# A change to a kernel

A Trainium2 kernel in Tile for eight cores. Each change is traced through the code before it is run; then its result is given, and at the end why.

## The inputs

From the reference program:

~~~python
kernel_name = 'mk_metaformer_d2_conv_nchw128_67af74'
~~~

The reference program's inputs, by name, type and shape, before any split over the cores:

~~~text
x: bfloat16 [4, 128, 128, 128]
L0_conv_w_off: bfloat16 [18, 128, 3, 3]
L0_conv_w_conv: bfloat16 [128, 128, 3, 3]
L0_ffn_router_w: bfloat16 [128, 8]
L0_ffn_router_b: bfloat16 [8]
L0_ffn_expert_w: bfloat16 [8, 128, 128]
L0_ffn_expert_b: bfloat16 [8, 128]
L1_conv_alphas: bfloat16 [128, 128]
L1_conv_betas: bfloat16 [128, 128]
L1_ffn_gate_w: bfloat16 [64, 128]
L1_ffn_gate_b: bfloat16 [64]
L1_ffn_weight1: bfloat16 [64, 129, 512]
L1_ffn_weight2: bfloat16 [64, 513, 128]
~~~

## The kernel

This version passes the check below. Parts that the changes do not touch are left out, as marked.

~~~python
# ... lines 1 to 3 stand in the diff
from concourse import mybir
from concourse.libnrt import ArmIdentity, get_dma_mask_from_physical
F32 = mybir.dt.float32
F16 = mybir.dt.float16
BF16 = mybir.dt.bfloat16
ALU = mybir.AluOpType
ACT = mybir.ActivationFunctionType
AX = mybir.AxisListType
_STAGE = 4
NB = 9
NJ = 11
GW = 132
XW = 136
def input_shard_spec():
    ex = ("core_a", "core_b", "hbm")
    return {"L1_ffn_weight1": (ex, None, None), "L1_ffn_weight2": (ex, None, None)}
def kernel(tc, ins, outs):
    nc = tc.nc
    es = ExitStack()
    with es:
        _body(tc, nc, ins, outs, es)
def _affine_eq(nc, t, base, pattern, cm, fill):
    nc.gpsimd.affine_select(out=t, in_=t, compare_op=ALU.not_equal, fill=fill,
                            base=base, pattern=pattern, channel_multiplier=cm)
def _body(tc, nc, ins, outs, es):
    out = outs[0]
    x = ins["x"]
    pid = nc.partition_id()
    half = nc.snap(pid % 2) if hasattr(nc, "snap") else pid % 2
# ... lines 33 to 306 stand in the diff
    PSUM = bass.MemoryType.PSUM
    def stats(pool, psx, psv, src, n, eps):
        xc = psx.tile([128, 512], F32, name="xc_ps")
        nc.tensor.matmul(xc[:, 0:n], cmat[:], src, start=True, stop=True)
        sq = pool.tile([128, 512], BF16, name="sq")
        nc.scalar.activation(out=sq[:, 0:n], in_=xc[:, 0:n], func=ACT.Square)
        return xc, sq
    x2 = big.tile([128, 65 * 128], F16, name="x2", tag="B")
    with ExitStack() as ph:
        cw = ph.enter_context(tc.tile_pool(name="cw", bufs=1))
        CE = cw.tile([128, 8, 128], F16, name="CE")
        CR = cw.tile([128, 8], F16, name="CR")
        rb8 = cw.tile([128, 8], F32, name="rb8")
        bsel = cw.tile([104, 13, 128], F16, name="bsel")
        wgt8 = cw.tile([128, 8], F32, name="wgt8")
        with tc.tile_pool(name="ml", bufs=1) as ml, tc.tile_pool(name="mlp", bufs=2, space=PSUM) as mlp:
            er = ml.tile([128, 8, 128], BF16, name="er")
            nc.sync.dma_start(out=er[:], in_=ins["L0_ffn_expert_w"][:, :, :].rearrange("e d c -> d e c"))
            rr = ml.tile([128, 8], BF16, name="rr")
            nc.sync.dma_start(out=rr[:], in_=ins["L0_ffn_router_w"][:, :])
            rbr = ml.tile([128, 8], BF16, name="rbr")
            nc.sync.dma_start(out=rbr[:], in_=ins["L0_ffn_router_b"][:].partition_broadcast(128))
            nc.vector.tensor_copy(out=rb8[:], in_=rbr[:])
            for hh in range(2):
                p = mlp.tile([128, 4, 128], F32, name="p")
                nc.tensor.matmul(p[:], cmat[:], er[:, 4 * hh:4 * hh + 4, :], start=True, stop=True)
                nc.vector.tensor_copy(out=CE[:, 4 * hh:4 * hh + 4, :], in_=p[:])
            p = mlp.tile([128, 8], F32, name="p")
            nc.tensor.matmul(p[:], cmat[:], rr[:], start=True, stop=True)
            nc.vector.tensor_copy(out=CR[:], in_=p[:])
            eb = ml.tile([104, 128], BF16, name="eb")
            for t in range(13):
                nc.sync.dma_start(out=eb[8 * t:8 * t + 8, :], in_=ins["L0_ffn_expert_b"][:, :])
            nc.vector.tensor_copy(out=bsel[:], in_=eb[:].unsqueeze(1).to_broadcast([104, 13, 128]))
            nc.gpsimd.affine_select(out=bsel[:], in_=bsel[:], compare_op=ALU.is_ge, fill=0.0, base=0,
                                    pattern=[[-8, 13], [0, 128]], channel_multiplier=1)
            nc.gpsimd.affine_select(out=bsel[:], in_=bsel[:], compare_op=ALU.is_ge, fill=0.0, base=7,
                                    pattern=[[8, 13], [0, 128]], channel_multiplier=-1)
            nc.gpsimd.iota(wgt8[:], pattern=[[-1, 8]], base=8, channel_multiplier=0,
                           allow_small_or_imprecise_dtypes=True)
        wk = ph.enter_context(tc.tile_pool(name="mwk", bufs=2))
        ps_x = ph.enter_context(tc.tile_pool(name="mps_x", bufs=1, space=PSUM))
        ps_v = ph.enter_context(tc.tile_pool(name="mps_v", bufs=1, space=PSUM))
        ps_e = ph.enter_context(tc.tile_pool(name="mps_e", bufs=2, space=PSUM))
        ps_a = ph.enter_context(tc.tile_pool(name="mps_a", bufs=2, space=PSUM))
        for bt in range(5):
            T = 13
            c0b = bt * T * 128
            sm = ps_v.tile([128, T, 9], F32, name="sm")
            for q in range(4):
                nt = 4 if q < 3 else 1
                src = x1[:, c0b + 512 * q:c0b + 512 * q + 128 * nt]
                xc, sq = stats(wk, ps_x, None, src, 128 * nt, 1)
                for t in range(nt):
                    tt = 4 * q + t
                    nc.tensor.matmul(sm[:, tt, 0:1], sq[:, 128 * t:128 * t + 128], ones[:], start=True, stop=True)
                    nc.tensor.matmul(sm[:, tt, 1:9], x1[:, c0b + 128 * tt:c0b + 128 * tt + 128], CR[:], start=True, stop=True)
            rs = wk.tile([128, T, 1], F32, name="rs")
            nc.scalar.activation(out=rs[:], in_=sm[:, :, 0:1], func=ACT.Ln, bias=epsc[:, 1:2])
            nc.scalar.activation(out=rs[:], in_=rs[:], func=ACT.Exp, scale=-0.5)
            lo = wk.tile([128, T, 8], F32, name="lo")
            rbc = rs[:].to_broadcast([128, T, 8])
            wbc = wgt8[:].unsqueeze(1).to_broadcast([128, T, 8])
            nc.vector.tensor_tensor(out=lo[:], in0=sm[:, :, 1:9], in1=rbc, op=ALU.mult)
            nc.vector.tensor_tensor(out=lo[:], in0=lo[:], in1=rb8[:].unsqueeze(1).to_broadcast([128, T, 8]), op=ALU.add)
            m1 = wk.tile([128, T, 1], F32, name="m1")
            nc.vector.tensor_reduce(out=m1[:], in_=lo[:], axis=AX.X, op=ALU.max)
            lc = wk.tile([128, T, 8], F32, name="lc")
            nc.vector.tensor_tensor(out=lc[:], in0=lo[:], in1=m1[:].to_broadcast([128, T, 8]), op=ALU.subtract)
            oh = []
            cur = lc
            for r in range(2):
                mx = wk.tile([128, T, 1], F32, name=f"mx{r}")
                if r == 1:
                    nc.vector.tensor_reduce(out=mx[:], in_=cur[:], axis=AX.X, op=ALU.max)
                eq = wk.tile([128, T, 8], F32, name=f"eq{r}")
                if r == 0:
                    nc.vector.scalar_tensor_tensor(out=eq[:], in0=cur[:], scalar=0.0, in1=wbc, op0=ALU.is_equal, op1=ALU.mult)
                else:
                    nc.vector.tensor_tensor(out=eq[:], in0=cur[:], in1=mx[:].to_broadcast([128, T, 8]), op=ALU.is_equal)
                    nc.vector.tensor_tensor(out=eq[:], in0=eq[:], in1=wbc, op=ALU.mult)
                wm = wk.tile([128, T, 1], F32, name=f"wm{r}")
                nc.vector.tensor_reduce(out=wm[:], in_=eq[:], axis=AX.X, op=ALU.max)
                o = wk.tile([128, T, 8], F32, name=f"oh{r}")
                nc.vector.tensor_tensor(out=o[:], in0=eq[:], in1=wm[:].to_broadcast([128, T, 8]), op=ALU.is_equal)
                oh.append(o)
                if r == 0:
                    l2 = wk.tile([128, T, 8], F32, name="l2")
                    nc.vector.scalar_tensor_tensor(out=l2[:], in0=o[:], scalar=-1e30, in1=lc[:], op0=ALU.mult, op1=ALU.add)
                    cur = l2
            e2 = wk.tile([128, T, 1], F32, name="e2")
            nc.scalar.activation(out=e2[:], in_=mx[:], func=ACT.Exp)
            den = wk.tile([128, T, 1], F32, name="den")
            nc.vector.tensor_scalar(out=den[:], in0=e2[:], scalar1=1.0, scalar2=None, op0=ALU.add)
            nc.vector.reciprocal(out=den[:], in_=den[:])
            ga = wk.tile([128, T, 8], F32, name="ga")
            nc.vector.tensor_tensor(out=ga[:], in0=oh[1][:], in1=e2[:].to_broadcast([128, T, 8]), op=ALU.mult)
            nc.vector.tensor_tensor(out=ga[:], in0=ga[:], in1=oh[0][:], op=ALU.add)
            nc.vector.tensor_tensor(out=ga[:], in0=ga[:], in1=den[:].to_broadcast([128, T, 8]), op=ALU.mult)
            g16 = wk.tile([128, T, 8], F16, name="g16")
            nc.vector.tensor_copy(out=g16[:], in_=ga[:])
            gs = wk.tile([128, T, 8], F32, name="gs")
            nc.vector.tensor_tensor(out=gs[:], in0=ga[:], in1=rbc, op=ALU.mult)
            gtp = ps_x.tile([104, 128], F16, name="xc_ps")
            nc.tensor.transpose(gtp[:], g16[:].rearrange("p t e -> p (t e)"), ident[:])
            gt = wk.tile([104, 128], F16, name="gt")
            nc.scalar.copy(out=gt[:], in_=gtp[:])
            for q in range(4):
                nt = 4 if q < 3 else 1
                cc0 = c0b + 512 * q
                acc = ps_a.tile([128, 512], F32, name="acc")
                nc.tensor.matmul(acc[:, 0:128 * nt], ident[:], x1[:, cc0:cc0 + 128 * nt], start=True, stop=False)
                for t in range(nt):
                    tt = 4 * q + t
                    ep = ps_e.tile([128, 8, 128], F32, name="ep")
                    xt = x1[:, cc0 + 128 * t:cc0 + 128 * t + 128]
                    for hh in range(2):
                        nc.tensor.matmul(ep[:, 4 * hh:4 * hh + 4, :], xt, CE[:, 4 * hh:4 * hh + 4, :], start=True, stop=True)
                    Y = wk.tile([128, 8, 128], F16, name="Y")
                    nc.vector.tensor_tensor(out=Y[:], in0=ep[:], in1=gs[:, tt, :].unsqueeze(2).to_broadcast([128, 8, 128]),
                                            op=ALU.mult)
                    for e in range(8):
                        nc.tensor.matmul(acc[:, 128 * t:128 * t + 128], Y[:, e, :], ident[:], start=False, stop=False)
                    nc.tensor.matmul(acc[:, 128 * t:128 * t + 128], bsel[:, tt, :], gt[:], start=False, stop=(t == nt - 1))
                nc.scalar.copy(out=x2[:, cc0:cc0 + 128 * nt], in_=acc[:, 0:128 * nt])
    if _STAGE == 2:
        _gather(tc, nc, x2[:, 0:8192], out)
        return
    def ln_chunk(wk, ps_x, ps_v, ps_r, src, n, eps, dst):
        nt = n // 128
        xc, sq = stats(wk, ps_x, None, src, n, eps)
        xcs = wk.tile([128, 512], F16, name="xcs")
        nc.vector.tensor_copy(out=xcs[:, 0:n], in_=xc[:, 0:n])
        vp = ps_v.tile([128, 4], F32, name="vp")
        for t in range(nt):
            nc.tensor.matmul(vp[:, t:t + 1], sq[:, 128 * t:128 * t + 128], ones[:], start=True, stop=True)
        rs = wk.tile([128, 4], F32, name="rs")
        nc.scalar.activation(out=rs[:, 0:nt], in_=vp[:, 0:nt], func=ACT.Ln, bias=epsc[:, eps:eps + 1])
        r16 = wk.tile([128, 4], F16, name="r16")
        nc.scalar.activation(out=r16[:, 0:nt], in_=rs[:, 0:nt], func=ACT.Exp, scale=-0.5)
        rb = ps_r.tile([128, 512], F32, name="rb")
        for t in range(nt):
            nc.tensor.matmul(rb[:, 128 * t:128 * t + 128], r16[:, t:t + 1].to_broadcast([128, 128]), ident[:],
                             start=True, stop=True)
        dst(rb, xcs, nt)
    x3 = big.tile([128, 8192], F16, name="x3", tag="A")
    with ExitStack() as ph:
        wk = ph.enter_context(tc.tile_pool(name="cwk", bufs=2))
        zp = ph.enter_context(tc.tile_pool(name="czp", bufs=1))
        ps_x = ph.enter_context(tc.tile_pool(name="cps_x", bufs=2, space=PSUM))
        ps_v = ph.enter_context(tc.tile_pool(name="cps_v", bufs=1, space=PSUM))
        ps_r = ph.enter_context(tc.tile_pool(name="cps_r", bufs=2, space=PSUM))
        ps_o = ph.enter_context(tc.tile_pool(name="cps_o", bufs=2, space=PSUM))
        alr = zp.tile([128, 128], BF16, name="alr")
        nc.sync.dma_start(out=alr[:], in_=ins["L1_conv_alphas"][:, :])
# ... lines 462 to 465 left out
        nc.tensor.transpose(atp[:], al16[:], ident[:])
        nc.vector.tensor_copy(out=alT[:], in_=atp[:])
        zr = zp.tile([128, 64, 129], F16, name="zr")
        for q in range(16):
            l0 = 64 - 4 * q - 3
            def dst(rb, xcs, nt, l0=l0):
                for i in range(4):
                    nc.vector.tensor_tensor(
                        out=zr[:, 64 - l0 - i, 1:129],
                        in0=rb[:, 128 * i:128 * i + 128][:, ::-1],
                        in1=xcs[:, 128 * i:128 * i + 128][:, ::-1], op=ALU.mult)
            ln_chunk(wk, ps_x, ps_v, ps_r, x2[:, l0 * 128:l0 * 128 + 512], 512, 0, dst)
            op = ps_o.tile([128, 4, 128], F32, name="o_ps")
            nc.tensor.matmul(op[:], ident[:], x2[:, 512 * q:512 * q + 512], start=True, stop=False)
            nc.tensor.matmul(op[:, :, 1:128], alT[:], zr[:, 4 * q:4 * q + 4, 1:128], start=False, stop=False)
            nc.tensor.matmul(op[:, :, 0:1], alT[:], zr[:, 4 * q:4 * q + 4, 128:129], start=False, stop=True)
            nc.scalar.copy(out=x3[:, 512 * q:512 * q + 512], in_=op[:].rearrange("p r w -> p (r w)"))
    if _STAGE == 3:
        _gather(tc, nc, x3[:], out)
        return
    fb = big.tile([128, 8192], BF16, name="fb", tag="B")
    with ExitStack() as ph:
        wk = ph.enter_context(tc.tile_pool(name="fwk", bufs=2))
        zp = ph.enter_context(tc.tile_pool(name="fzp", bufs=1))
        gwr = zp.tile([64, 128], BF16, name="gwr")
        nc.sync.dma_start(out=gwr[:], in_=ins["L1_ffn_gate_w"][:, :])
# ... lines 492 to 494 left out
        for h in range(2):
            nc.sync.dma_start(out=gbr[64 * h:64 * h + 64, :], in_=ins["L1_ffn_gate_b"][:].unsqueeze(1))
# ... lines 497 to 499 left out
        nc.sync.dma_start(out=w1[:], in_=ins["L1_ffn_weight1"][:, 0:128, :].rearrange("e d h -> d e h"))
        w2 = zp.tile([128, 8, 4, 128], BF16, name="w2")
        for e in range(8):
            nc.sync.dma_start(out=w2[:, e], in_=ins["L1_ffn_weight2"][e, 0:512, :].rearrange("(m p) o -> p m o", p=128))
        b1r = zp.tile([32, 128], BF16, name="b1r")
        for e in range(8):
            nc.sync.dma_start(out=b1r[4 * e:4 * e + 4, :], in_=ins["L1_ffn_weight1"][e, 128, :].rearrange("(m p) -> m p", p=128))
# ... lines 507 to 509 left out
        nc.sync.dma_start(out=b2r[:], in_=ins["L1_ffn_weight2"][:, 512, :])
# ... lines 511 to 514 left out
        L = zp.tile([128, 4096], F32, name="Lg")
# ... lines 516 to 518 left out
        with ExitStack() as p1:
            ps_x = p1.enter_context(tc.tile_pool(name="fps_x", bufs=2, space=PSUM))
            ps_v = p1.enter_context(tc.tile_pool(name="fps_v", bufs=1, space=PSUM))
            ps_r = p1.enter_context(tc.tile_pool(name="fps_r", bufs=2, space=PSUM))
            ps_l = p1.enter_context(tc.tile_pool(name="fps_l", bufs=1, space=PSUM))
            ps_t = p1.enter_context(tc.tile_pool(name="fps_t", bufs=2, space=PSUM))
            tp = ps_t.tile([128, 64], F16, name="tp")
            nc.tensor.transpose(tp[:], gw16[:], ident[0:64, 0:64])
            nc.vector.tensor_copy(out=gwT[:], in_=tp[:])
            tp = ps_t.tile([128, 32], F16, name="tp")
            nc.tensor.transpose(tp[:], b116[:], ident[0:32, 0:32])
            nc.vector.tensor_copy(out=b1[:], in_=tp[:])
            tp = ps_t.tile([128, 8], F16, name="tp")
            nc.tensor.transpose(tp[:], b216[:], ident[0:8, 0:8])
            nc.vector.tensor_copy(out=b2[:], in_=tp[:])
            for q in range(8):
                lp = ps_l.tile([128, 512], F32, name="lp")
                for h in range(2):
                    cc0 = 4096 * h + 512 * q
                    def dst(rb, xcs, nt, cc0=cc0):
                        nc.vector.tensor_tensor(out=z3[:, cc0:cc0 + 512], in0=rb[:], in1=xcs[:], op=ALU.mult)
                    ln_chunk(wk, ps_x, ps_v, ps_r, x3[:, cc0:cc0 + 512], 512, 1, dst)
                    nc.tensor.matmul(lp[64 * h:64 * h + 64, :], gwT[:], z3[:, cc0:cc0 + 512], start=True, stop=True)
                    tp = ps_t.tile([128, 4, 128], F16, name="tp")
                    for t in range(4):
                        nc.tensor.transpose(tp[:, t, :], z3[:, cc0 + 128 * t:cc0 + 128 * t + 128], ident[:])
                    nc.scalar.copy(out=z3T[:, cc0 // 128:cc0 // 128 + 4, :], in_=tp[:])
                nc.scalar.activation(out=L[:, 512 * q:512 * q + 512], in_=lp[:], func=ACT.Identity, bias=gb[:, 0:1])
        pk = zp.tile([128, 9], F32, name="pk")
        nc.vector.max(out=pk[:, 0:8], in_=L[:])
        nm = zp.tile([128, 1], F32, name="nm")
        nc.vector.tensor_scalar(out=nm[:], in0=pk[:, 0:1], scalar1=-1.0, scalar2=None, op0=ALU.mult)
        E = zp.tile([128, 4096], F16, name="E")
        nc.scalar.activation(out=E[:], in_=L[:], func=ACT.Exp, bias=nm[:, 0:1], accum_out=pk[:, 8:9])
# ... lines 553 to 558 left out
        for h in range(2):
            pm = zp.tile([128, 2, 64], F32, name=f"perm{h}")
            nc.gpsimd.memset(pm[:], 0.0)
            _affine_eq(nc, pm[:], -64 * h, [[0, 2], [-1, 64]], 1, 1.0)
            perm.append(pm)
        mine = zp.tile([128, 2, 9], F32, name="mine")
        nc.vector.tensor_copy(out=mine[:], in_=allp[:, bass.ds(img * 2, 2), :])
# ... lines 566 to 569 left out
        with ExitStack() as p2:
            ps1 = p2.enter_context(tc.tile_pool(name="gps1", bufs=1, space=PSUM))
            ps2 = p2.enter_context(tc.tile_pool(name="gps2", bufs=2, space=PSUM))
            cp = ps1.tile([128, 2, 18], F32, name="cp")
            for h in range(2):
                nc.tensor.matmul(cp[:, h, :], perm[h][:].rearrange("p a b -> p (a b)"),
                                 mine[:].rearrange("p a b -> p (a b)"), start=True, stop=True)
            cand = zp.tile([128, 4, 9], F32, name="cand")
            nc.vector.tensor_copy(out=cand[:], in_=cp[:].rearrange("p h (g v) -> p (h g) v", v=9))
# ... lines 579 to 582 left out
            nc.scalar.activation(out=dm[:], in_=dm[:], func=ACT.Exp)
            nc.vector.tensor_tensor(out=dm[:], in0=dm[:], in1=cand[:, :, 8:9].rearrange("p g v -> p (g v)"), op=ALU.mult)
            Z = zp.tile([128, 1], F32, name="Z")
            nc.vector.tensor_reduce(out=Z[:], in_=dm[:], axis=AX.X, op=ALU.add)
# ... lines 587 to 589 left out
            nc.scalar.activation(out=f[:], in_=f[:], func=ACT.Exp)
            nc.vector.tensor_tensor(out=f[:], in0=f[:], in1=Z[:], op=ALU.mult)
            pp = ps1.tile([128, 64], F32, name="pp")
            for q in range(8):
                sl = slice(512 * q, 512 * q + 512)
                mk = wk.tile([128, 512], F32, name="mk")
                nc.vector.tensor_scalar(out=mk[:], in0=L[:, sl], scalar1=t8[:, 7:8], scalar2=f[:, 0:1],
                                        op0=ALU.is_ge, op1=ALU.mult)
                nc.vector.tensor_tensor(out=P[:, sl], in0=mk[:], in1=E[:, sl], op=ALU.mult)
                tp = ps2.tile([128, 4, 128], F16, name="tp2")
                for t in range(4):
                    nc.tensor.transpose(tp[:, t, :], P[:, 512 * q + 128 * t:512 * q + 128 * t + 128], ident[:])
                nc.scalar.copy(out=PT[:, 4 * q:4 * q + 4, :], in_=tp[:])
# ... lines 603 to 614 left out
            nc.vector.tensor_tensor(out=pl[:], in0=pv[:, 0], in1=pv[:, 1], op=ALU.add)
# ... lines 616 to 669 left out
def _gather(tc, nc, src, out):
    with tc.tile_pool(name="fin", bufs=1) as fin:
# ... lines 672 to 705 left out
~~~

## The check

Each version is built for the chip and then run in the instruction-level simulator with its race detector on. The run must end, and the outputs must be finite and agree with the reference within bounds. A version can fail by a data race, a semaphore race, a deadlock, NaN or inf, wrong values, a read of memory that it has not written, or a refusal by the build. The simulator fills memory that was never written with NaN and refuses most reads of bytes that still belong to an earlier tile. Tile gives a tile its slot at its first write; tiles of one tag take their slots in the order in which the code first writes them, while other ready work may be reordered; a deadlock over slots is found when the kernel is built.

## Change 1, to the kernel above

~~~diff
--- before.py
+++ after.py
@@ -1,3 +1,4 @@
+import heapq
 from contextlib import ExitStack
 import concourse.bass as bass
 import concourse.tile as tile
@@ -33,274 +34,295 @@
     img = nc.snap(pid // 2) if hasattr(nc, "snap") else pid // 2
     const = es.enter_context(tc.tile_pool(name="const", bufs=1))
     big = es.enter_context(tc.tile_pool(name="big", bufs=1))
+    PSUM = bass.MemoryType.PSUM
     nc.scalar.preload_act_table_set("natural_log_exp_and_others")
+    x1 = big.tile([128, 65 * 128], F16, name="x1", tag="A")
     ident = const.tile([128, 128], F16, name="ident")
-    nc.vector.memset(ident[:], 0.0)
-    _affine_eq(nc, ident[:], 0, [[-1, 128]], 1, 1.0)
     cmat = const.tile([128, 128], F16, name="cmat")
-    nc.vector.tensor_scalar(out=cmat[:], in0=ident[:], scalar1=-1.0 / 128, scalar2=None, op0=ALU.add)
     ones = const.tile([128, 1], BF16, name="ones")
-    nc.vector.memset(ones[:], 1.0 / 128)
-    hsel = const.tile([128, 2], F32, name="hsel")
-    nc.vector.memset(hsel[:, 0:1], 0.0)
-    nc.vector.memset(hsel[:, 1:2], 1.0)
-    hflag = const.tile([128, 1], F32, name="hflag")
-    nc.sync.dma_start(out=hflag[:], in_=hsel[:, bass.ds(half, 1)])
     epsc = const.tile([128, 2], F32, name="epsc")
-    nc.vector.memset(epsc[:, 0:1], 1e-6)
-    nc.vector.memset(epsc[:, 1:2], 1e-5)
-    argw = []
-    sel = []
-    for g, nt in ((0, 5), (1, 4)):
-        a = const.tile([21, nt, 24], F16, name=f"argw{g}")
-        v = const.tile([21, nt, 24], F16, name=f"argv{g}")
-        nc.gpsimd.iota(v[:, :, 0:8], pattern=[[0, nt], [-1, 8]], base=2, channel_multiplier=0,
-                       allow_small_or_imprecise_dtypes=True)
-        nc.gpsimd.iota(v[:, :, 8:24], pattern=[[0, nt], [-1, 16]], base=2, channel_multiplier=0,
-                       allow_small_or_imprecise_dtypes=True)
-        nc.gpsimd.affine_select(out=a[:], in_=v[:], compare_op=ALU.is_equal, fill=0.0, base=-20,
-                                pattern=[[0, nt], [0, 24]], channel_multiplier=1)
-        for (c0, c1, dd) in ((0, 8, 0), (8, 24, 1)):
-            n = c1 - c0
-            _affine_eq(nc, a[:, :, c0:c1], -(10 * g + dd), [[-2, nt], [0, n]], 1, 1.0)
-            _affine_eq(nc, a[:, :, c0:c1], -(18 + dd), [[0, nt], [0, n]], 1, 1.0)
-        argw.append(a)
-        s = const.tile([24 * nt, nt, 128], F16, name=f"sel{g}")
-        nc.vector.memset(s[:], 0.0)
-        _affine_eq(nc, s[:].rearrange("p t (a b) -> p t a b", b=16), 0, [[-24, nt], [-1, 8], [0, 16]], 1, 1.0)
-        _affine_eq(nc, s[:].rearrange("p t (a b) -> p t a b", b=16), -8, [[-24, nt], [0, 8], [-1, 16]], 1, 1.0)
-        sel.append(s)
-    woff = const.tile([128, 9, 18], F16, name="woff")
-    wcv = const.tile([128, 9, 128], F16, name="wcv")
-    with tc.tile_pool(name="wl", bufs=1) as wl, tc.tile_pool(name="wlp", bufs=2, space=bass.MemoryType.PSUM) as wlp:
-        wc_raw = wl.tile([128, 128 * 9], BF16, name="wc_raw")
-        nc.sync.dma_start(out=wc_raw[:], in_=ins["L0_conv_w_conv"][:, :, :, :].rearrange("o c a b -> o (c a b)"))
-        wo_raw = wl.tile([18, 128 * 9], BF16, name="wo_raw")
-        nc.sync.dma_start(out=wo_raw[:], in_=ins["L0_conv_w_off"][:, :, :, :].rearrange("o c a b -> o (c a b)"))
-        wc16 = wl.tile([128, 9, 128], F16, name="wc16")
-        nc.vector.tensor_copy(out=wc16[:], in_=wc_raw[:].rearrange("o (c k) -> o k c", k=9))
-        wo16 = wl.tile([18, 9, 128], F16, name="wo16")
-        nc.vector.tensor_copy(out=wo16[:], in_=wo_raw[:].rearrange("o (c k) -> o k c", k=9))
-        for k in range(9):
-            p = wlp.tile([128, 128], F16, name="wp")
-            nc.tensor.transpose(p[:], wc16[:, k, :], ident[:])
-            nc.vector.tensor_copy(out=wcv[:, k, :], in_=p[:])
-            p2 = wlp.tile([128, 18], F16, name="wp2")
-            nc.tensor.transpose(p2[:], wo16[:, k, :], ident[0:18, 0:18])
-            nc.vector.tensor_copy(out=woff[:, k, :], in_=p2[:])
-    x1 = big.tile([128, 65 * 128], F16, name="x1", tag="A")
     with ExitStack() as ph:
         xp = ph.enter_context(tc.tile_pool(name="xp", bufs=1))
-        PSUM = bass.MemoryType.PSUM
-        ps_s = ph.enter_context(tc.tile_pool(name="ps_s", bufs=2, space=bass.MemoryType.PSUM))
-        ps_g = ph.enter_context(tc.tile_pool(name="ps_g", bufs=2, space=bass.MemoryType.PSUM))
-        ps_m = ph.enter_context(tc.tile_pool(name="ps_m", bufs=2, space=bass.MemoryType.PSUM))
-        ocs = []
-        for s in range(2):
-            oc = xp.tile([21, 36, GW], F16, name=f"oc{s}")
-            nc.gpsimd.memset(oc[:], 0.0)
-            ocs.append(oc)
-        with tc.tile_pool(name="cst", bufs=1) as cst:
-            c0 = cst.tile([1, 36, GW], F16, name="c0")
-            c1 = cst.tile([1, 36, GW], F16, name="c1")
-            c2 = cst.tile([1, 36, GW], F16, name="c2")
-            nc.gpsimd.iota(c0[:].rearrange("p (b r) w -> p b r w", r=4), pattern=[[0, 9], [1, 4], [0, GW]], base=0,
-                           channel_multiplier=0, allow_small_or_imprecise_dtypes=True)
-            nc.gpsimd.iota(c1[:].rearrange("p r (j c) -> p r j c", c=12), pattern=[[0, 36], [0, 11], [1, 12]], base=0,
-                           channel_multiplier=0, allow_small_or_imprecise_dtypes=True)
-            nc.vector.memset(c2[:], 1.0)
-            for oc in ocs:
-                nc.sync.dma_start(out=oc[18:19], in_=c0[:])
-                nc.sync.dma_start(out=oc[19:20], in_=c1[:])
-                nc.sync.dma_start(out=oc[20:21], in_=c2[:])
         wk = ph.enter_context(tc.tile_pool(name="wk", bufs=2))
         gp = ph.enter_context(tc.tile_pool(name="gp", bufs=3))
-        segs = []
+        ps_s = ph.enter_context(tc.tile_pool(name="ps_s", bufs=2, space=PSUM))
+        ps_g = ph.enter_context(tc.tile_pool(name="ps_g", bufs=2, space=PSUM))
+        ps_m = ph.enter_context(tc.tile_pool(name="ps_m", bufs=2, space=PSUM))
+        xrs = [xp.tile([128, 40, 128], BF16, name=f"xr{s}") for s in range(2)]
+        wo_raw = xp.tile([18, 128 * 9], BF16, name="wo_raw")
+        wc_raw = xp.tile([128, 128 * 9], BF16, name="wc_raw")
+        def xload(s, r0, n, src):
+            nc.sync.dma_start(out=xrs[s][:, r0:r0 + n, :],
+                              in_=x[bass.ds(img, 1), :, bass.ds(src, n), :].rearrange("o c r w -> (o c) r w"))
+        xload(0, 0, 8, 93 - half * 64)
+        nc.sync.dma_start(out=wo_raw[:], in_=ins["L0_conv_w_off"][:, :, :, :].rearrange("o c a b -> o (c a b)"))
+        xload(0, 8, 27, 101 - half * 64)
+        xload(0, 35, 5, half * 64)
+        nc.sync.dma_start(out=wc_raw[:], in_=ins["L0_conv_w_conv"][:, :, :, :].rearrange("o c a b -> o (c a b)"))
+        nc.vector.memset(ident[:], 0.0)
+        _affine_eq(nc, ident[:], 0, [[-1, 128]], 1, 1.0)
+        hsel = xp.tile([128, 2], F32, name="hsel")
+        nc.vector.memset(hsel[:, 0:1], 0.0)
+        nc.vector.memset(hsel[:, 1:2], 1.0)
+        hflag = xp.tile([128, 1], F32, name="hflag")
+        nc.sync.dma_start(out=hflag[:], in_=hsel[:, bass.ds(half, 1)])
+        xload(1, 0, 3, 125 - half * 64)
+        xload(1, 3, 37, half * 64)
+        nc.vector.memset(ones[:], 1.0 / 128)
+        nc.vector.memset(epsc[:, 0:1], 1e-6)
+        nc.vector.memset(epsc[:, 1:2], 1e-5)
+        woff = xp.tile([128, 9, 32], F16, name="woff")
+        nc.vector.memset(woff[:], 0.0)
+        nc.vector.tensor_scalar(out=cmat[:], in0=ident[:], scalar1=-1.0 / 128, scalar2=None, op0=ALU.add)
+        identb = xp.tile([128, 128], BF16, name="identb")
+        nc.vector.tensor_copy(out=identb[:], in_=ident[:])
+        xns, offs, ocs = [], [], []
         for s in range(2):
-            nrow = 32 + s
-            xr = xp.tile([128, 40, 128], BF16, name=f"xr{s}")
-            if s == 0:
-                pieces = [(0, 35, 93 - half * 64), (35, 5, half * 64)]
-                mrow = (35, 40)
-            else:
-                pieces = [(0, 3, 125 - half * 64), (3, 37, half * 64)]
-                mrow = (0, 3)
-            for (r0, n, src) in pieces:
-                nc.sync.dma_start(
-                    out=xr[:, r0:r0 + n, :],
-                    in_=x[bass.ds(img, 1), :, bass.ds(src, n), :].rearrange("o c r w -> (o c) r w"))
-            nc.vector.tensor_scalar(out=xr[:, mrow[0]:mrow[1], :], in0=xr[:, mrow[0]:mrow[1], :],
-                                    scalar1=hflag[:, 0:1], scalar2=None, op0=ALU.mult)
             xn = xp.tile([128, 40, XW], F16, name=f"xn{s}")
             nc.gpsimd.memset(xn[:, :, 0:3], 0.0)
             nc.gpsimd.memset(xn[:, :, 131:XW], 0.0)
-            segs.append((nrow, xr, xn, ocs[s]))
-        offs = [xp.tile([18, 33, 128], F16, name=f"off{s}") for s in range(2)]
-        def ln0(s, h):
-            nrow, xr, xn, oc = segs[s]
-            xc = ps_m.tile([128, 512], F32, name="m_ps")
-            nc.tensor.matmul(xc[:], cmat[:], xr[:, 4 * h:4 * h + 4, :], start=True, stop=True)
-            sq = wk.tile([128, 512], BF16, name="sq")
-            nc.scalar.activation(out=sq[:], in_=xc[:], func=ACT.Square)
-            xcs = wk.tile([128, 512], F16, name="xcs")
-            nc.vector.tensor_copy(out=xcs[:], in_=xc[:])
-            vp = ps_m.tile([128, 4], F32, name="m_ps")
-            for t in range(4):
-                nc.tensor.matmul(vp[:, t:t + 1], sq[:, 128 * t:128 * t + 128], ones[:], start=True, stop=True)
-            rs = wk.tile([128, 4], F32, name="rs")
-            nc.scalar.activation(out=rs[:], in_=vp[:], func=ACT.Ln, bias=epsc[:, 0:1])
-            r16 = wk.tile([128, 4], F16, name="r16")
-            nc.scalar.activation(out=r16[:], in_=rs[:], func=ACT.Exp, scale=-0.5)
-            rb = ps_m.tile([128, 512], F32, name="m_ps")
-            for t in range(4):
-                nc.tensor.matmul(rb[:, 128 * t:128 * t + 128], r16[:, t:t + 1].to_broadcast([128, 128]), ident[:],
-                                 start=True, stop=True)
-            nc.vector.tensor_tensor(out=xn[:, 4 * h:4 * h + 4, 3:131],
-                                    in0=rb[:].rearrange("p (r w) -> p r w", r=4),
-                                    in1=xcs[:].rearrange("p (r w) -> p r w", r=4), op=ALU.mult)
-        def offconv(s, y):
-            nrow, xr, xn, oc = segs[s]
-            n = min(4, nrow - y)
-            op = ps_m.tile([18, 4, 128], F32, name="m_ps")
-            for k in range(9):
-                ky, kx = k // 3, k % 3
-                nc.tensor.matmul(op[:, 0:n, :], woff[:, k, :],
-                                 xn[:, y + ky + 2:y + ky + 2 + n, kx + 2:kx + 130],
-                                 start=(k == 0), stop=(k == 8))
-            nc.vector.tensor_copy(out=offs[s][:, y:y + n, :], in_=op[:, 0:n, :])
-        def offshift(s, y, n):
-            nrow, xr, xn, oc = segs[s]
-            n = min(n, nrow - y)
-            for k in range(9):
-                ky, kx = k // 3, k % 3
-                nc.sync.dma_start(out=oc[2 * k:2 * k + 2, ky + y:ky + y + n, kx:kx + 128],
-                                  in_=offs[s][2 * k:2 * k + 2, y:y + n, :])
-        def pre_units(s):
-            nrow = segs[s][0]
+            xns.append(xn)
+            off = xp.tile([96, 33, GW], F16, name=f"off{s}")
+            nc.gpsimd.memset(off[:, :, 128:GW], 0.0)
+            offs.append(off)
+            oc = xp.tile([96, 36, GW], F16, name=f"oc{s}")
+            nc.vector.memset(oc[:], 0.0)
+            ocs.append(oc)
+        c0 = xp.tile([1, 4, GW], F16, name="c0")
+        c1 = xp.tile([1, 4, GW], F16, name="c1")
+        c2 = xp.tile([1, 4, GW], F16, name="c2")
+        nc.gpsimd.iota(c0[:], pattern=[[1, 4], [0, GW]], base=0, channel_multiplier=0,
+                       allow_small_or_imprecise_dtypes=True)
+        nc.gpsimd.iota(c1[:].rearrange("p r (j c) -> p r j c", c=12), pattern=[[0, 4], [0, 11], [1, 12]], base=0,
+                       channel_multiplier=0, allow_small_or_imprecise_dtypes=True)
+        nc.vector.memset(c2[:], 1.0)
+        for oc in ocs:
+            for q, c in enumerate((c0, c1, c2)):
+                nc.sync.dma_start(out=oc[9 + q:10 + q].rearrange("p (b r) w -> p b (r w)", r=4),
+                                  in_=c[:].rearrange("p r w -> p (r w)").unsqueeze(1).to_broadcast([1, 9, 4 * GW]))
+        for s, (a0, a1) in ((0, (35, 40)), (1, (0, 3))):
+            nc.vector.tensor_scalar(out=xrs[s][:, a0:a1, :], in0=xrs[s][:, a0:a1, :],
+                                    scalar1=hflag[:, 0:1], scalar2=None, op0=ALU.mult)
+        wcv = xp.tile([128, 9, 128], F16, name="wcv")
+        p2 = ps_m.tile([128, 9, 18], BF16, name="m_ps")
+        for k in range(9):
+            nc.tensor.transpose(p2[:, k, :], wo_raw[:, k::9], identb[0:18, 0:18])
+        for d in range(2):
+            nc.vector.tensor_copy(out=woff[:, :, 16 * d:16 * d + 9], in_=p2[:, :, d::2])
+        def conv_weights():
+            for k0 in (0, 5):
+                n = 5 if k0 == 0 else 4
+                p = ps_m.tile([128, 5, 128], BF16, name="m_ps")
+                for k in range(n):
+                    nc.tensor.transpose(p[:, k, :], wc_raw[:, k0 + k::9], identb[:])
+                nc.vector.tensor_copy(out=wcv[:, k0:k0 + n, :], in_=p[:, 0:n, :])
+        argw, sel = [], []
+        for g, nt in ((0, 5), (1, 4)):
+            a = xp.tile([96, nt, 24], F16, name=f"argw{g}")
+            v = xp.tile([96, nt, 24], F16, name=f"argv{g}")
+            nc.gpsimd.iota(v[:, :, 0:8], pattern=[[0, nt], [-1, 8]], base=2, channel_multiplier=0,
+                           allow_small_or_imprecise_dtypes=True)
+            nc.gpsimd.iota(v[:, :, 8:24], pattern=[[0, nt], [-1, 16]], base=2, channel_multiplier=0,
+                           allow_small_or_imprecise_dtypes=True)
+            nc.gpsimd.affine_select(out=a[:], in_=v[:], compare_op=ALU.is_equal, fill=0.0, base=-11,
+                                    pattern=[[0, nt], [0, 24]], channel_multiplier=1)
+            for (q0, q1, dd) in ((0, 8, 0), (8, 24, 1)):
+                n = q1 - q0
+                for gg in range(3):
+                    _affine_eq(nc, a[:, :, q0:q1], -(32 * gg + 16 * dd + 5 * g), [[-1, nt], [0, n]], 1, 1.0)
+                _affine_eq(nc, a[:, :, q0:q1], -(9 + dd), [[0, nt], [0, n]], 1, 1.0)
+            argw.append(a)
+        for g, nt in ((0, 5), (1, 4)):
+            s_ = xp.tile([24 * nt, nt, 128], F16, name=f"sel{g}")
+            nc.gpsimd.memset(s_[:], 0.0)
+            _affine_eq(nc, s_[:].rearrange("p t (a b) -> p t a b", b=16), 0, [[-24, nt], [-1, 8], [0, 16]], 1, 1.0)
+            _affine_eq(nc, s_[:].rearrange("p t (a b) -> p t a b", b=16), -8, [[-24, nt], [0, 8], [-1, 16]], 1, 1.0)
+            sel.append(s_)
+        bands = [(s, b) for s in range(2) for b in range(NB)]
+        nbands = len(bands)
+        lgs, Ss, xpts, Gs, lnst = {}, {}, {}, {}, {}
+        def ln_units(i):
+            s, b = bands[i]
             u = []
-            for h in range(10):
-                u.append(lambda h=h: ln0(s, h))
-                if h >= 2:
-                    y = 4 * (h - 2)
-                    u.append(lambda y=y: offconv(s, y))
-                    if h % 4 == 1 and h < 9:
-                        u.append(lambda y=y: offshift(s, y - 12, 16))
-            if s == 1:
-                u.append(lambda: offconv(s, 32))
-            u.append(lambda: offshift(s, 16, 17))
+            for h in ((0, 1) if b == 0 else (b + 1,)):
+                def ua(h=h):
+                    xc = (ps_g.tile([128, 512], F32, name="g_ps") if i < 4 else ps_m.tile([128, 512], F32, name="m_ps"))
+                    nc.tensor.matmul(xc[:], cmat[:], xrs[s][:, 4 * h:4 * h + 4, :], start=True, stop=True)
+                    sq = wk.tile([128, 512], BF16, name="sq")
+                    nc.scalar.activation(out=sq[:], in_=xc[:], func=ACT.Square)
+                    lnst[s, h] = [sq, None]
+                    def later():
+                        xcs = wk.tile([128, 512], F16, name="xcs")
+                        nc.vector.tensor_copy(out=xcs[:], in_=xc[:])
+                        lnst[s, h][1] = xcs
+                    return later
+                def ub(h=h):
+                    sq, xcs = lnst[s, h]
+                    vp = ps_m.tile([128, 4], F32, name="m_ps")
+                    for t in range(4):
+                        nc.tensor.matmul(vp[:, t:t + 1], sq[:, 128 * t:128 * t + 128], ones[:], start=True, stop=True)
+                    def later():
+                        rs = wk.tile([128, 4], F32, name="rs")
+                        nc.scalar.activation(out=rs[:], in_=vp[:], func=ACT.Ln, bias=epsc[:, 0:1])
+                        r16 = wk.tile([128, 4], F16, name="r16")
+                        nc.scalar.activation(out=r16[:], in_=rs[:], func=ACT.Exp, scale=-0.5)
+                        lnst[s, h].append(r16)
+                    return later
+                def uc(h=h):
+                    sq, xcs, r16 = lnst.pop((s, h))
+                    rb = (ps_s.tile([128, 512], F32, name="s_ps") if i < 3 else ps_m.tile([128, 512], F32, name="m_ps"))
+                    for t in range(4):
+                        nc.tensor.matmul(rb[:, 128 * t:128 * t + 128], r16[:, t:t + 1].to_broadcast([128, 128]),
+                                         ident[:], start=True, stop=True)
+                    return lambda: nc.vector.tensor_tensor(
+                        out=xns[s][:, 4 * h:4 * h + 4, 3:131], in0=rb[:].rearrange("p (r w) -> p r w", r=4),
+                        in1=xcs[:].rearrange("p (r w) -> p r w", r=4), op=ALU.mult)
+                u += [ua, ub, uc]
             return u
-        bands = [(s, b) for s in range(2) for b in range(NB)]
-        lgs, Ss, xpts, Gs = {}, {}, {}, {}
-        def band_pre(i):
+        def off_units(i):
             s, b = bands[i]
-            nrow, xr, xn, oc = segs[s]
-            u = []
+            y = 4 * b
+            n = min(4, 32 + s - y)
+            if n <= 0:
+                return []
+            def uo():
+                op = ps_m.tile([96, 4, 128], F32, name="m_ps")
+                for kx in range(3):
+                    for ky in range(3):
+                        nc.tensor.matmul(op[32 * ky:32 * ky + 32, 0:n, :], woff[:, 3 * ky + kx, :],
+                                         xns[s][:, y + ky + 2:y + ky + 2 + n, kx + 2:kx + 130],
+                                         start=(kx == 0), stop=(kx == 2))
+                return lambda: nc.vector.tensor_copy(out=offs[s][:, y:y + n, 0:128], in_=op[:, 0:n, :])
+            def us():
+                for k in range(9):
+                    ky, kx = k // 3, k % 3
+                    o0, i0, w = (ky + y) * GW + kx, y * GW, n * GW - 4
+                    eng = (nc.sync, nc.scalar)[k % 2] if s == 0 and b < 2 else nc.sync
+                    eng.dma_start(out=ocs[s][:].rearrange("q r w -> q (r w)")[k:k + 81:16, o0:o0 + w],
+                                  in_=offs[s][:].rearrange("q r w -> q (r w)")[k:k + 81:16, i0:i0 + w])
+            return [uo, us]
+        def band_rows(i):
+            s, b = bands[i]
+            return min(4, 34 + s - 4 * b)
+        def pre_units(i):
+            s, b = bands[i]
+            nh = (band_rows(i) + 1) // 2
             lgs[i] = [None, None]
             def args(g):
-                nt = 5 - g
-                m = 24 * nt
+                m = 24 * (5 - g)
                 L = wk.tile([120, 528], F16, name=f"L{g}")
                 ap = ps_s.tile([128, 2, 512], F32, name="s_ps")
-                for hh in range(2):
+                for hh in range(nh):
                     nc.tensor.matmul(ap[0:m, hh, 0:264], argw[g][:].rearrange("p t j -> p (t j)"),
-                                     oc[:, 4 * b + 2 * hh:4 * b + 2 * hh + 2, :], start=True, stop=True)
+                                     ocs[s][:, 4 * b + 2 * hh:4 * b + 2 * hh + 2, :], start=True, stop=True)
                 t1 = wk.tile([120, 2, 264], F32, name="t1")
-                nc.scalar.activation(out=t1[0:m], in_=ap[0:m, :, 0:264], func=ACT.Abs)
-                nc.gpsimd.tensor_scalar(out=t1[0:m], in0=t1[0:m], scalar1=1.0 - 2.0 ** -24, scalar2=0.0,
+                nc.scalar.activation(out=t1[0:m, 0:nh], in_=ap[0:m, 0:nh, 0:264], func=ACT.Abs)
+                nc.gpsimd.tensor_scalar(out=t1[0:m, 0:nh], in0=t1[0:m, 0:nh], scalar1=1.0 - 2.0 ** -24, scalar2=0.0,
                                         op0=ALU.min, op1=ALU.max)
-                nc.scalar.activation(out=L[0:m, :].rearrange("p (h w) -> p h w", h=2), in_=t1[0:m],
+                lgs[i][g] = (L, t1)
+            def logs(g):
+                m = 24 * (5 - g)
+                L, t1 = lgs[i][g]
+                nc.scalar.activation(out=L[0:m, :].rearrange("p (h w) -> p h w", h=2)[:, 0:nh], in_=t1[0:m, 0:nh],
                                      func=ACT.Ln, scale=-1.0, bias=1.0)
                 lgs[i][g] = L
             xw = wk.tile([128, NJ, 8, 16], F16, name="xw")
-            xpt = wk.tile([128, NJ, 128], F16, name="xpt")
+            xpt = gp.tile([128, NJ, 128], F16, name="xpt")
             xpts[i] = xpt
             def win():
-                base = xn[:, 4 * b:4 * b + 8, 0:16]
+                base = xns[s][:, 4 * b:4 * b + 8, 0:16]
                 src = bass.AP(tensor=base.tensor, offset=base.offset, ap=[list(base.ap[0]), [12, NJ], [XW, 8], [1, 16]])
                 nc.gpsimd.tensor_copy(out=xw[:], in_=src)
             def tps(j0, j1):
                 tp = ps_m.tile([128, 6, 128], F16, name="m_ps")
                 for j in range(j0, j1):
                     nc.tensor.transpose(tp[:, j - j0, :], xw[:, j].rearrange("p a b -> p (a b)"), ident[:])
-                nc.vector.tensor_copy(out=xpt[:, j0:j1, :], in_=tp[:, 0:j1 - j0, :])
-            return [lambda: args(0), win, lambda: args(1), lambda: tps(0, 6), lambda: tps(6, NJ)]
-        def band_sel(i, k):
+                return lambda: nc.vector.tensor_copy(out=xpt[:, j0:j1, :], in_=tp[:, 0:j1 - j0, :])
+            return [lambda: args(0), win, lambda: args(1), lambda: tps(0, 6), lambda: tps(6, NJ), lambda: logs(0), lambda: logs(1)]
+        def sel_unit(i, k):
             if k == 0:
                 S_new = wk.tile([128, 9, 4, GW], F16, name="S")
                 Ss[i] = S_new
             g, t = (0, k) if k < 5 else (1, k - 5)
             m = 24 * (5 - g)
             sp = ps_s.tile([128, 2, 512], F32, name="s_ps")
-            for hh in range(2):
+            nh = (band_rows(i) + 1) // 2
+            for hh in range(nh):
                 nc.tensor.matmul(sp[:, hh, 0:264], sel[g][:, t, :], lgs[i][g][0:m, 264 * hh:264 * hh + 264],
                                  start=True, stop=True)
-            nc.scalar.activation(out=Ss[i][:, k, :, :].rearrange("p (h r) w -> p h (r w)", h=2),
-                                 in_=sp[:, :, 0:264], func=ACT.Exp)
-        def band_smp(i, j):
+            nc.scalar.activation(out=Ss[i][:, k, :, :].rearrange("p (h r) w -> p h (r w)", h=2)[:, 0:nh],
+                                 in_=sp[:, 0:nh, 0:264], func=ACT.Exp)
+        def smp_unit(i, j):
             if j == 0:
                 G_new = gp.tile([128, 9, 4, GW], F16, name="G")
                 Gs[i] = G_new
             gq = ps_g.tile([128, 9, 4, 12], F32, name="g_ps")
-            nc.tensor.matmul(gq[:], xpts[i][:, j, :], Ss[i][:, :, :, 12 * j:12 * j + 12], start=True, stop=True)
-            if j in (5, 10):
-                nc.scalar.copy(out=Gs[i][:, :, :, 12 * j:12 * j + 12], in_=gq[:])
+            nr = band_rows(i)
+            n = min(12, 130 - 12 * j)
+            nc.tensor.matmul(gq[:, :, 0:nr, 0:n], xpts[i][:, j, :], Ss[i][:, :, 0:nr, 12 * j:12 * j + n], start=True, stop=True)
+            if j in (5,):
+                nc.scalar.copy(out=Gs[i][:, :, 0:nr, 12 * j:12 * j + n], in_=gq[:, :, 0:nr, 0:n])
             else:
-                nc.vector.tensor_copy(out=Gs[i][:, :, :, 12 * j:12 * j + 12], in_=gq[:])
-        def band_conv(i):
+                nc.vector.tensor_copy(out=Gs[i][:, :, 0:nr, 12 * j:12 * j + n], in_=gq[:, :, 0:nr, 0:n])
+        def conv_unit(i, hb):
             s, b = bands[i]
-            nrow, xr, xn, oc = segs[s]
-            y0 = 4 * b
-            n = min(4, nrow - y0)
+            y0 = 4 * b + 2 * hb
+            n = min(2, 32 + s - y0)
             if n <= 0:
                 return []
-            cp = ps_m.tile([128, 4, 128], F32, name="m_ps")
-            mms = []
-            for k in range(9):
-                ky, kx = k // 3, k % 3
-                n0 = min(n, 4 - ky)
-                mms.append((k, i, 0, n0, ky, kx))
-                if n > n0:
-                    mms.append((k, i + 1, n0, n, 0, kx))
-            def some(lo, hi):
-                for q in range(lo, min(hi, len(mms))):
-                    (k, bb, a0, a1, r0, kx) = mms[q]
-                    nc.tensor.matmul(cp[:, a0:a1, :], wcv[:, k, :],
-                                     Gs[bb][:, k, r0:r0 + a1 - a0, kx:kx + 128],
+            def u():
+                cp = ps_m.tile([128, 2, 128], F32, name="m_ps")
+                mms = []
+                for k in range(9):
+                    ky, kx = k // 3, k % 3
+                    r = 2 * hb + ky
+                    a = max(0, min(n, 4 - r))
+                    if a > 0:
+                        mms.append((k, i, 0, a, r, kx))
+                    if a < n:
+                        mms.append((k, i + 1, a, n, r + a - 4, kx))
+                for q, (k, bb, a0, a1, r0, kx) in enumerate(mms):
+                    nc.tensor.matmul(cp[:, a0:a1, :], wcv[:, k, :], Gs[bb][:, k, r0:r0 + a1 - a0, kx:kx + 128],
                                      start=(q == 0), stop=(q == len(mms) - 1))
-            def fin():
                 base = (32 * s + y0) * 128
-                nc.vector.tensor_tensor(out=x1[:, base:base + n * 128].rearrange("p (r w) -> p r w", w=128),
-                                        in0=cp[:, 0:n, :], in1=xr[:, 3 + y0:3 + y0 + n, :], op=ALU.add)
-            return [lambda: some(0, 4), lambda: some(4, 8), lambda: some(8, 12), lambda: some(12, 99), fin]
-        for u in pre_units(0):
-            u()
-        for u in band_pre(0):
-            u()
-        late = pre_units(1)
-        n = len(bands)
-        nlate = NB - 2
-        for i in range(n + 3):
-            lists = []
-            if i + 1 < n:
-                lists.append(band_pre(i + 1))
-            if i < n:
-                lists.append([lambda i=i, k=k: band_sel(i, k) for k in range(9)])
-            if 0 <= i - 1 < n:
-                lists.append([lambda i=i, j=j: band_smp(i - 1, j) for j in range(NJ)])
-            if 0 <= i - 3 < n:
-                c = band_conv(i - 3)
-                if c:
-                    lists.append(c)
-            if i < nlate:
-                q = -(-len(late) // (nlate - i))
-                lists.append(late[:q])
-                late = late[q:]
-            items = []
-            for li, l in enumerate(lists):
-                for p, f in enumerate(l):
-                    items.append(((p + 0.5) / len(l), li, f))
-            for _, _, f in sorted(items, key=lambda t: (t[0], t[1])):
-                f()
+                return lambda: nc.vector.tensor_tensor(
+                    out=x1[:, base:base + n * 128].rearrange("p (r w) -> p r w", w=128),
+                    in0=cp[:, 0:n, :], in1=xrs[s][:, 3 + y0:3 + y0 + n, :], op=ALU.add)
+            return [u]
+        ET = mybir.EngineType
+        ph.enter_context(tc.manual_schedule(engines={ET.Activation}))
+        seq = []
+        for t in range(-4, nbands + 3):
+            ok = lambda q: 0 <= q < nbands
+            if ok(t - 1):
+                seq += [(t + 0.06 + (j + 0.5) / NJ, 0, lambda i=t - 1, j=j: smp_unit(i, j)) for j in range(NJ)]
+            if ok(t):
+                seq += [(t + (k + 0.5) / 9.5, 1, lambda i=t, k=k: sel_unit(i, k)) for k in range(9)]
+            if ok(t + 1):
+                for q, f in zip((0.3, 0.32, 0.45, 0.55, 0.65, 0.8, 0.93), pre_units(t + 1)):
+                    seq.append((t + q, 2, f))
+            if ok(t - 3):
+                seq += [(t + 0.4, 3, f) for f in conv_unit(t - 3, 1)]
+            if ok(t - 2):
+                seq += [(t + 0.85, 3, f) for f in conv_unit(t - 2, 0)]
+            if ok(t + 2):
+                seq += [(t + q, 4, f) for q, f in zip((0.1, 0.2), off_units(t + 2))]
+            if ok(t + 4):
+                l = ln_units(t + 4)
+                seq += [(t + 0.08 + 0.9 * p / len(l), 5, f) for p, f in enumerate(l)]
+            if t == -1:
+                seq.append((t + 0.5, 6, conv_weights))
+        n_ = 0
+        heap = []
+        for it in seq:
+            heapq.heappush(heap, (it[0], it[1], n_, it[2]))
+            n_ += 1
+        while heap:
+            p, li, _, f = heapq.heappop(heap)
+            r = f()
+            if callable(r):
+                heapq.heappush(heap, (p + 0.07, li, n_, r))
+                n_ += 1
     if _STAGE == 1:
         _gather(tc, nc, x1[:, 0:8192], out)
         return
~~~

### Trace

1. Hunks in order.
 - `import heapq`. `x1` and `PSUM` move up. `const` keeps only `ident`, `cmat`, `ones`, `epsc`.
 - `xr`, `wo_raw`, `wc_raw` load early in pieces.
 - `woff` becomes [128,9,32]. `off` becomes [96,33,132] and `oc` [96,36,132], with constants on partitions 9 to 11.
 - Weight transposes become BF16 from strided slices into `m_ps`.
 - `argw` has 96 rows.
 - LN uses `g_ps`/`s_ps` early, then `m_ps`.
 - The offset conv is split over three column groups.
 - `xpt` moves to `gp` (3 slots). Logs are split from `args`. The last bands are trimmed. Conv goes in two-row halves.
 - A heap orders the units, with `manual_schedule` for Activation.

2. PSUM. `ps_s` has 2 slots of [128,2,512] F32, 4 banks. `ps_g` has 2 banks and `ps_m` has 2. That is 8, exactly all. Largest `m_ps` is 2048 B; `p` [128,5,128] BF16 is 1280 B; `gq` is 1728 B. The removed `wlp` pool had closed earlier anyway.

3. SBUF per partition.
 - `big` 33280; `const` about 576.
 - `xp`: xr 20480, raws 4608, xn 21760, off 17424, oc 19008, c0-c2 3168, wcv 2304, sel 2304, woff/identb/argw/argv/hsel about 1760. Sum 92816.
 - `wk`: 2 × 18656 = 37312. `gp`: 3 × 12320 = 36960.
 - Total about 200900 against about 212,800. It fits by about 12 KB.

4. x pieces. Rows 0..34 from 93 become 0..7 from 93 and 8..34 from 101; 101+27=128 for half 0. The others match the old list. The `hflag` multiply covers rows 35:40 and 0:3 as before, and is written before any LN unit.

5. Weights. `wo_raw[:, k::9]` gives the 128 channels of position k; output `p2[:, k, :]` starts at 36k bytes, a 4-byte multiple, with an even run of 18. Input, identity and output are all BF16. Column 16d+tap takes `p2[:, :, d::2]`, that is o = 2·tap+d. The other columns are zero from the memset. Correct.

6. Offset conv. Can `start=(kx == 0)` three times in one bank erase partial sums? Outputs sit at partitions 0, 32 and 64, each 32 wide. The Trainium skill's PSUM page limits the clear to the bank times the quadrants written, so the three groups are independent. All 96 rows of `op` are written, so the copy to `offs` reads nothing unset.

7. Shift DMA. `k:k+81:16` names k, k+16, ..., k+80, at most 88: tap k, both directions, three ky partials. Partition stepping is in the leading dimension only. For y=0, n=4, w=524: the source crosses columns 128:132, which gpsimd zeroed. In the destination those zeros fall on columns kx+128.. and the next row's 0..kx-1, which should be zero. The last row stops at kx+127. Last trip s=1, y=32, n=1: row 34 of 36. Partitions 9 to 11 are never named, so the constants survive.

8. `argw`. Ones stand at p = 32gg+16dd+5g+t, at 9 for rows and 10 for columns; `base=-11` keeps `v` at 11. Three partials plus constants sum to the old argument. Each partial is rounded to F16 instead of the sum once, an error of the same order as before.

9. LN closures. With three units, ua is at .08 (copy .15), ub at .38 (`append` .45), uc at .68. With six units the spacing is .15 against the delay .07. So `sq, xcs = lnst[s, h]` sees two entries, and the `pop` sees three, with `xcs` set.

10. Offset timing. uo at t+.1, its copy at t+.17, `us` at t+.2: the DMA follows the write of `offs`. Args for band i come at i-1+.3, after `off_units(i)` at i-2+.2. The last xn row needed is 4b+7, given by h=b+1 two periods earlier. Band 8 of s=0 has no offset unit; its rows 32 and 33 came from y=28 with ky up to 2.

11. Does deferred evacuation deadlock `m_ps`, with Activation held in order? Open intervals in a late period: xc .08-.15, uo .10-.17, vp .38-.45, conv .40-.47, tp .55-.62, tp .65-.72, rb .68-.75, conv .85-.92. At most two are open. The six-unit period t=5 (band 9): xc .53-.60 with tp .55-.62, tp .65-.72 with vp .68-.75, rb .83-.90 with conv .85-.92. Again two. So no slot waits on a reader coming later in code order, and keeping Activation in order closes no cycle.

12. Other slots.
 - S[t+1] starts at t+1.053; the last read of S[t-1] is `smp_unit(t-1, 10)` at t+1.014. Thin, but ordered.
 - G[i] is last read at i+2.4; G[i+3] starts at i+4.1.
 - xpt[i] is read until i+2.01; xpt[i+3] is written from i+2.62.
 - Both `t1` tiles of a band are read at .80 and .93, before the next at 1.3.
 - `g_ps` and `s_ps` uses by LN end before sampling and selection contend for them in code order.

13. Trimmed reads. `band_rows` is 2 for s=0,b=8, so nh=1: L, S and G get rows 0 and 1, and conv of band 7, hb=1, ky=2 reads rows 0:2. For s=1,b=8 it is 3, nh=2, and conv with n=1 reads rows 0 to 2. At j=10, n=10 fills columns to 129; conv reads kx+127 ≤ 129. No unwritten byte is read.

14. Conv halves. hb=0: r+n ≤ 4, all from band i. hb=1: ky=1 splits a=1 with next-band row 0; ky=2 takes next-band rows 0:2. The first matmul covers all n rows with the start flag. hb=1 runs at i+3.4, after G[i+1] ends at i+3.01.

15. Heap. `n_` is unique, so functions are never compared. Tiles made early inside `pre_units` take slots only at first write, in band order.

16. Removed names (`hsel`, `hflag`, `argw`, `wcv`) do not appear in the printed later code; the omitted lines are not judged. `manual_schedule` is not described, so its exact rule stays a residual risk.

17. Weighing. No certain or possible fault was found. The riskiest access is the flat shift DMA through `offs` padding, closed by `nc.gpsimd.memset(off[:, :, 128:GW], 0.0)`; next is the two-slot `m_ps` rotation, where step 11 counts at most two open. A pass is forecast.

Verdict before the run: it passes the check (chance of passing: 80 in 100).

### Result

The version passed the check.

## Why change 1 passed

A near version deadlocked:

~~~text
concourse.bass_interp.DeadlockException: Deadlock detected!
Tile xpt_613 (needed by I-693, InstTensorCopy from kernel.py::230) is waiting for a slot of tag 'xpt' (without tag= or offset=, a tile's tag is its name) of pool 'wk' (bufs=2); all of that tag's slots are held by xpt_413, xpt_501.
Tile g_ps_733 (needed by I-734, InstMatmult from kernel.py::249) is waiting for a slot of tag 'g_ps' (without tag= or offset=, a tile's tag is its name) of pool 'ps_g' (bufs=2); all of that tag's slots are held by g_ps_703, g_ps_717.
If the tiles on a line above must be live at the same time, raise bufs= for their tag or give some of them another tag.
[cut]
~~~

From that version to this one (the hunks that bear on the fault; 9 others are left out):

~~~diff
--- before.py
+++ after.py
@@ -203,10 +213,10 @@
                 L = wk.tile([120, 528], F16, name=f"L{g}")
                 ap = ps_s.tile([128, 2, 512], F32, name="s_ps")
-                for hh in range(2):
+                for hh in range(nh):
                     nc.tensor.matmul(ap[0:m, hh, 0:264], argw[g][:].rearrange("p t j -> p (t j)"),
                                      ocs[s][:, 4 * b + 2 * hh:4 * b + 2 * hh + 2, :], start=True, stop=True)
                 t1 = wk.tile([120, 2, 264], F32, name="t1")
-                nc.scalar.activation(out=t1[0:m], in_=ap[0:m, :, 0:264], func=ACT.Abs)
-                nc.gpsimd.tensor_scalar(out=t1[0:m], in0=t1[0:m], scalar1=1.0 - 2.0 ** -24, scalar2=0.0,
+                nc.scalar.activation(out=t1[0:m, 0:nh], in_=ap[0:m, 0:nh, 0:264], func=ACT.Abs)
+                nc.gpsimd.tensor_scalar(out=t1[0:m, 0:nh], in0=t1[0:m, 0:nh], scalar1=1.0 - 2.0 ** -24, scalar2=0.0,
                                         op0=ALU.min, op1=ALU.max)
                 lgs[i][g] = (L, t1)
@@ -214,9 +224,9 @@
                 m = 24 * (5 - g)
                 L, t1 = lgs[i][g]
-                nc.scalar.activation(out=L[0:m, :].rearrange("p (h w) -> p h w", h=2), in_=t1[0:m],
+                nc.scalar.activation(out=L[0:m, :].rearrange("p (h w) -> p h w", h=2)[:, 0:nh], in_=t1[0:m, 0:nh],
                                      func=ACT.Ln, scale=-1.0, bias=1.0)
                 lgs[i][g] = L
             xw = wk.tile([128, NJ, 8, 16], F16, name="xw")
-            xpt = wk.tile([128, NJ, 128], F16, name="xpt")
+            xpt = gp.tile([128, NJ, 128], F16, name="xpt")
             xpts[i] = xpt
             def win():
@@ -247,9 +258,11 @@
                 Gs[i] = G_new
             gq = ps_g.tile([128, 9, 4, 12], F32, name="g_ps")
-            nc.tensor.matmul(gq[:], xpts[i][:, j, :], Ss[i][:, :, :, 12 * j:12 * j + 12], start=True, stop=True)
+            nr = band_rows(i)
+            n = min(12, 130 - 12 * j)
+            nc.tensor.matmul(gq[:, :, 0:nr, 0:n], xpts[i][:, j, :], Ss[i][:, :, 0:nr, 12 * j:12 * j + n], start=True, stop=True)
             if j in (5,):
-                nc.scalar.copy(out=Gs[i][:, :, :, 12 * j:12 * j + 12], in_=gq[:])
+                nc.scalar.copy(out=Gs[i][:, :, 0:nr, 12 * j:12 * j + n], in_=gq[:, :, 0:nr, 0:n])
             else:
-                nc.vector.tensor_copy(out=Gs[i][:, :, :, 12 * j:12 * j + 12], in_=gq[:])
+                nc.vector.tensor_copy(out=Gs[i][:, :, 0:nr, 12 * j:12 * j + n], in_=gq[:, :, 0:nr, 0:n])
         def conv_unit(i, hb):
             s, b = bands[i]
~~~

The tight spot is the `xpt` slot. In period t, `pre_units(t + 1)` writes a new `xpt` while `smp_unit(t - 1, j)` still reads the one from two bands before.

The near version kept `xpt` in `wk` with two slots. Its unit positions and its fixed engine orders are not among the printed hunks. At this version's positions, two slots would make the write at t+0.62 wait for the tile of band t-1, last read at about t+1.01. The copy I-693 would then need a slot whose last readers come later in the code. The message fits: `xpt_413` and `xpt_501` hold both slots. `g_ps_703` and `g_ps_717` likely wait for DVE copies queued behind I-693, so the matmul I-734 gets no slot for `g_ps_733` and `xpt_413` is never released.

The rule comes from the message and the code: where order is fixed, a first write may not need a slot whose last reader stands behind it on its engine or waits for work queued behind it, as the `g_ps` copies were here. Now `xpt = gp.tile(...)` has three slots. The write at t+0.62 needs the tile of band t-2, last read at about t+0.01. In this version `tc.manual_schedule(engines={ET.Activation})` names only Activation, and the copy in `tps` is deferred; the printed hunks do not show whether the near version differed in either. Whether the third slot alone would suffice was not run.

On a chip. No chip run of this version is shown, and a pass in the simulator leaves that open.

The trace in hindsight. Step 12 decided it: "xpt[i] is read until i+2.01; xpt[i+3] is written from i+2.62" recounts correctly and is the near version's fault closed. Step 12 is also false in "G[i] is last read at i+2.4": `conv_unit(i, 1)` reads it at i+3.4, as step 14 has it. G[i+3] starts at i+4.1, so three slots still hold. Step 11 recounts to at most two open `m_ps` tiles. Step 16 left the rule of `manual_schedule` open; the result settles that this schedule builds, not the rule. Later uses in left-out lines rested on no evidence, and the pass settles those for the checker.

To carry over. When software-pipelined units are issued in a fixed engine order, compare, for each rotating tag, the position of a tile's first write with the last read of the tile whose slot it takes, including evacuation copies queued on the same engine.
